# A change to a kernel

A Trainium2 kernel in raw Bass. Each change is traced through the code before it is run; then its result is given, and at the end why.

## The inputs

From the reference program:

~~~python
kernel_name = 'mk_macaron_d2_jaxref_r4_19f759'
~~~

The reference program's inputs, by name, type and shape:

~~~text
L0_attn_hidden_states: float32 [2, 2048, 256]
L0_attn_Wq: float32 [256, 256]
L0_attn_bq: float32 [256]
L0_attn_Wk: float32 [256, 256]
L0_attn_bk: float32 [256]
L0_attn_Wv: float32 [256, 256]
L0_attn_bv: float32 [256]
L0_attn_W1: float32 [256, 256]
L0_attn_b1: float32 [256]
L0_attn_W2: float32 [256, 16]
L0_attn_b2: float32 [16]
L0_ffn_wg: float32 [256, 8]
L0_ffn_W: float32 [8, 256, 256]
L0_ffn_b: float32 [8, 256]
L1_attn_W_in: float32 [256, 256]
L1_attn_b_in: float32 [256]
L1_attn_W_out: float32 [256, 256]
L1_attn_b_out: float32 [256]
L1_attn_decay: float32 []
L1_attn_mix: float32 []
L1_ffn_Wg: float32 [256, 8]
L1_ffn_bg: float32 [8]
L1_ffn_W1: float32 [8, 256, 256]
L1_ffn_b1: float32 [8, 256]
L1_ffn_W2: float32 [8, 256, 256]
L1_ffn_b2: float32 [8, 256]
~~~

## The kernel

This version passes the check below. Parts that the changes do not touch are left out, as marked.

~~~python
from collections import namedtuple
import numpy as np
import concourse.bass as bass
from concourse import mybir
ALU = mybir.AluOpType
ACT = mybir.ActivationFunctionType
AX_X = mybir.AxisListType.X
F32 = mybir.dt.float32
BF16 = mybir.dt.bfloat16
I32 = mybir.dt.int32
F32R = mybir.dt.float32r
P = 128
B, S = 2, 2048
D = 256
KD = D // P
T = B * S
NT = T // P
TB = S // P
E = 8
CAP = T // E
NJ0 = T // P
NJ1 = 40
RW = D + 3
REGION = T + P
SPARE = E * REGION
GROUP = 8
NG = NT // GROUP
CUTS = ((0, 4), (4, 8), (8, 16), (16, 24), (24, 32))
H = 16
DH = D // H
BANK = 512
LN_EPS = 1e-5
STD_EPS = 1e-6
NORM_MIN = 1e-4
VC = 2 * DH + 2
VP = 3 * VC
RING = 6
LAG = 2
COLUMNS = 4
RING_X = 5
QPB = 4
ACT_KT = (1, 3, 5, 7, 9, 11, 13)
DVE_KT = tuple(t for t in range(TB) if t not in ACT_KT)
TOGETHER = ((0, 3), (3, 6), (6, 9), (9, 12), (12, 15), (15, 16))
GH = 3
CONTEXT_KT = (4, 6, 8, 10, 12)
LN_ALL = ((0, 4), (4, 12), (12, 20), (20, 28), (28, 32))
LN_HALF = ((0, 4), (4, 8), (8, 12), (12, 16))
LN_REST = ((16, 20), (20, 24), (24, 28), (28, 32))
LN_BASE = {"route0": 0, "attn": 5, "route1": 13, "route2": 18, "mixer": 23, "route3": 28}
ADD_BASE = {"attn": 0, "route2": NT}
# ... lines 52 to 54 left out
    def __init__(self, eng, sem):
        self.eng, self.sem, self.n = eng, sem, 0
    def mark(self, ins):
        ins.then_inc(self.sem, 1)
        self.n += 1
        return self.n
    def until(self, n):
        self.eng.wait_ge(self.sem, n)
    def step(self, ins):
        self.until(self.mark(ins))
class Area:
    def __init__(self, nc, stage, at):
        self.nc, self.stage, self.at = nc, stage, at
    def take(self, name, shape, dt=F32):
        size = {F32: 4, F32R: 4, I32: 4, BF16: 2}[dt] * int(np.prod(shape[1:]))
        self.at = (self.at + 31) // 32 * 32
        t = self.nc.alloc_sbuf_tensor_at(self.stage + name, shape, dt, offset=self.at)
        self.at += size
        return t
def group_of(h):
    return next(i for i, (lo, hi) in enumerate(TOGETHER) if lo <= h < hi)
def cut_of(t):
    return next(i for i, (lo, hi) in enumerate(CUTS) if lo <= t < hi)
def tiles_of(ap):
    return ap.rearrange("(t p) d -> p t d", p=P)
SEMS = (
    "x_in0 x_in1 x_in2 x_in3 x_in4 gates_in biases_in bias_split bias_stored consts "
    "pe_step act_step dve_step pool_step stage_end "
    "stat std scale added "
    "xn turned xtr logit lt lgt chosen counted pos slot scattered tables pads_from padded gaps exps gate "
    "empty_made emptied slots_empty w0_in xs_in0 xs_in1 xs_in2 xs_in3 xs_in4 xs_turned xst expert ys "
    "back0 back1 back2 y0_zeroed empty_stored spares_stored y_in0 y_in1 y_in2 y_in3 y_in4 "
    "raw_in bparts_zero bparts_in bparts split_hi split_lo "
    "m_turned m_hi m_lo m_first m_hs m_hturned m_hhi m_hlo m_second m_ys "
    "att_in bqk_in at_xn at_turned at_xt w1_hi w1_lo mb proj hm mean row rows_t rows_hi rows hid gt score z zvar zstd "
    "zq zk zq_stored vmm vz zkt zqt qtm nkt ones_set kz_hi kz_rest kz_mid kz_third "
    "a_hi a_rest a_mid a_left a_third b_hi b_rest b_mid b_third held_mm held held_parts "
    "qb_in0 qb_in1 sign_d sign_a acc sum times_q nf n2 over ctx "
    "mix_in scal mix_xn mix_turned mix_xt mix_zero mix_edge mix_old mix_inp mix_h mix_ht mix_state mix_o mix_tmp mix_x"
).split()
Sems = namedtuple("Sems", SEMS)
def plan(nc, a, out):
    k = Names()
    k.nc, k.a, k.out = nc, a, out
    k.s = Sems(*[nc.alloc_semaphore(n) for n in SEMS])
    k.vs = Steps(nc.vector, k.s.dve_step)
    k.sc = Steps(nc.scalar, k.s.act_step)
    k.ps = Steps(nc.gpsimd, k.s.pool_step)
    dram = lambda name, rows, width: nc.dram_tensor(name, [rows, width], F32, kind="Internal").ap()
    k.empty0 = dram("moe0_empty_slots", T, RW)
    k.slots0 = dram("moe0_slots", SPARE, RW)
    k.slots1 = dram("moe1_slots", SPARE + (NJ1 - NT) * P, RW)
    k.y_rows = dram("expert_rows", T + NJ1 * P, D)
    k.bias_parts = nc.dram_tensor("bias_parts", [2, 3, E * D], F32, kind="Internal").ap()
    k.zq_rows = nc.dram_tensor("q_rows", [B * H, S], F32, kind="Internal").ap()
    k.by_slot = k.slots0.rearrange("(e r) d -> e r d", r=REGION)[:, 0:CAP, :]
    m = Area(nc, "", nc.sbuf_base)
    k.X = m.take("residual", [P, NT, D])
    k.XN = m.take("normed", [P, NT, RW])
    k.XTR = m.take("normed_T", [P, 3, 2, KD, P])
    k.LNR = k.XTR[:, :, :, :, :].rearrange("p r i k c -> p r i (k c)")
# ... lines 116 to 121 left out
    k.r_max, k.r_rank, k.r_den, k.r_gate, k.r_keep, k.r_slot = (
        m.take("r_" + n, [P, NT]) for n in ("max", "rank", "den", "gate", "keep", "slot"))
    k.SLOT = m.take("slot_of_token", [P, NT], I32)
    k.CE = m.take("tile_counts", [P, 4, E])
    k.LE = m.take("tile_cmp", [P, 3, NJ1, E])
    k.GAPS = k.LE[:, :, :, :].rearrange("p i j e -> p (i j e)")[:, 0:NT * E].rearrange("p (t e) -> p t e", t=NT)
    k.TJ = m.take("tile_f", [P, 4, NJ1])
    k.EXI = m.take("tile_columns", [P, NJ1], I32)
    k.ROWI = m.take("tile_row", [P, NJ1], I32)
    k.PADI = m.take("pad_rows", [P, E], I32)
    k.PAD = m.take("pad_source", [P, RW - 1 + E])
    k.IDENT = m.take("identity", [P, P])
    k.UTRI = m.take("upper_bf", [P, P], BF16)
    k.ONESB = m.take("ones_bf", [P, P], BF16)
    k.ONESF = m.take("ones_f", [P, P])
    k.ROWS3B = m.take("first_rows_bf", [P, P], BF16)
    k.MINUSB = m.take("minus_ones_bf", [P, P], BF16)
    k.MINUSI = m.take("minus_identity_bf", [P, P], BF16)
    k.EPS = m.take("eps", [P, 2])
    k.REV = m.take("rank_of_expert", [P, E])
    k.REGCOL = m.take("expert_region", [P, E])
    k.JROW = m.take("tile_spare_row", [P, 2, NJ1])
    k.M128 = m.take("tile_start", [P, NT])
    k.JCOL = m.take("tile_index", [P, NJ1])
    k.WG = [m.take("wg0", [P, KD, E]), m.take("wg1", [P, KD, E])]
    k.BG1 = m.take("bg1", [P, E])
    k.BIAS = m.take("top1_biases", [P, 2, E * D // P])
    k.BIAS3 = m.take("top1_bias_parts", [P, 2, 3, E * D // P], F32R)
    k.LAYER = m.take("rows_of_layer", [P, 2, P], F32R)
    k.LAYERF = k.LE[:, :, :, :].rearrange("p i j e -> p (i j e)")[:, 2 * NT * E:2 * NT * E + 2 * P].rearrange("p (n c) -> p n c", n=2)
    k.half = [nc.alloc_psum_tensor(f"banks{i}", [P, 4, BANK], F32) for i in range(2)]
    k.bank = [k.half[i // 4][:, i % 4, :] for i in range(8)]
    stages = m.at
    k.top0 = plan_moe0(Area(nc, "a_", stages), True)
    plan_attention(k, Area(nc, "b_", stages))
    w = Area(nc, "", stages)
    k.W_HI, k.W_LO = ([w.take(f"w{n + 1}_{side}", [P, KD, E * D], F32R) for n in range(2)] for side in ("hi", "lo"))
    k.B_RAW = Area(nc, "", w.at).take("bias_parts_raw", [P, E * D])
    k.B_PARTS = w.take("bias_parts_in", [P, E * D], F32R)
    k.top0 = [k.top0, plan_moe0(Area(nc, "c_", w.at), False)]
    k.top1 = [plan_moe1(Area(nc, "d_", w.at))]
    plan_mixer(k, Area(nc, "e_", w.at))
# ... lines 164 to 166 left out
    k.w_raw = {(n, c): raw[:, (KD * n + c) * E * D:(KD * n + c + 1) * E * D] for n in range(2) for c in range(KD)}
    return k
def plan_moe0(m, first):
    t = Names()
    t.LT = m.take("logits_T", [E, 3, 2 * P])
    t.WT = m.take("w0", [P, KD, E, D])
    t.BB = m.take("b0", [P, E, D])
    t.XS = m.take("rows", [P, RING_X, 2, RW])
    t.XST = m.take("rows_T", [P, 3, 2, KD, P])
    t.YS = m.take("expert_out", [P, 3, 2, D])
    t.EMPTY = m.take("empty", [P, NT, RW]) if first else None
    return t
def plan_moe1(m):
    t = Names()
    t.LT = m.take("logits_T", [E, 3, 2 * P])
    t.XST = m.take("rows_T", [P, 2, 3, 2, KD, P], F32R)
    t.HT = m.take("hidden_T", [P, 2, 3, 2, KD, P], F32R)
    t.XS = m.take("rows", [P, RING_X, 2, RW])
    t.HS = m.take("hidden", [P, 3, 2, D])
    t.YS = m.take("expert_out", [P, 3, 2, D])
    return t
# ... lines 188 to 241 left out
def plan_mixer(k, m):
    t = k.mx = Names()
    t.XT = m.take("x_T", [P, 2, KD, BANK + 1])
    t.OLD, t.INP, t.HT, t.STATE = (m.take(n, [P, 2, KD, BANK]) for n in ("old", "mixed", "h", "state"))
    t.WIN, t.WOUT = (m.take(n, [P, KD, D]) for n in ("w_in", "w_out"))
    t.BIN = m.take("b_in", [P, KD])
    t.BOUT = m.take("b_out", [P, D])
    t.SCAL = m.take("scalars", [P, 3])
    t.TMPO = m.take("out_tmp", [P, 2, 2, D])
def dve_add(k, stage, t):
    nc, s = k.nc, k.s
    dve_rows_in(k, {"attn": 1, "route2": 2}[stage], t)
    nc.vector.scalar_tensor_tensor(out=k.X[:, t, :], in0=k.XN[:, t, 0:D], scalar=k.r_gate[:, t:t + 1], in1=k.X[:, t, :],
                                   op0=ALU.mult, op1=ALU.add).then_inc(s.added, 1)
def dve_rows_in(k, n, t):
    s, c = k.s, cut_of(t)
    if t == CUTS[c][0]:
        k.nc.vector.wait_ge((s.y_in0, s.y_in1, s.y_in2, s.y_in3, s.y_in4)[c], 16 * n)
def dve_statistics(k, stage, n, lo, hi):
    nc, s = k.nc, k.s
# ... lines 262 to 288 left out
def act_deviation(k, n, lo, hi):
    k.nc.scalar.wait_ge(k.s.stat, n + 1)
    k.nc.scalar.activation(k.SD[:, lo:hi], k.MV[:, lo:hi, 1], ACT.Sqrt, bias=k.EPS[:, 0:1]).then_inc(k.s.std, 1)
def dve_scale(k, n, lo, hi):
    nc = k.nc
    nc.vector.wait_ge(k.s.std, n + 1)
    k.vs.step(nc.vector.reciprocal(k.RSTD[:, lo:hi], k.SD[:, lo:hi]))
    nc.vector.scalar_tensor_tensor(out=k.SHIFTS[:, lo:hi], in0=k.MV[:, lo:hi, 0], scalar=-1.0, in1=k.RSTD[:, lo:hi],
                                   op0=ALU.mult, op1=ALU.mult).then_inc(k.s.scale, 1)
def act_normalise(k, t, dst):
    return k.nc.scalar.activation(dst, k.X[:, t, :], ACT.Identity, bias=k.SHIFTS[:, t:t + 1], scale=k.RSTD[:, t:t + 1])
def moe1_at(r):
    return r - 2 if r >= 2 else None
def pe_route(k, r):
    nc, s = k.nc, k.s
    pairs, at, g0 = NT // 2, r * NT // 2, r * NG
# ... lines 305 to 350 left out
    pairs, at = NT // 2, r * NT // 2
# ... lines 352 to 385 left out
    pairs = NT // 2
# ... lines 387 to 405 left out
        k.vs.step(nc.vector.scalar_tensor_tensor(out=k.r_slot[:, :], in0=k.r_rank[:, :], scalar=float(REGION),
                                                 in1=k.r_slot[:, :], op0=ALU.mult, op1=ALU.add))
# ... lines 408 to 413 left out
    nc, s, step = k.nc, k.s, k.vs.step
    lo, hi = g * GROUP, (g + 1) * GROUP
# ... lines 416 to 434 left out
    before = k.bank[5][:, 0:E * (GROUP + 1)].rearrange("p (e t) -> p e t", e=E)
# ... lines 436 to 443 left out
def dve_tables(k):
    nc, s, step = k.nc, k.s, k.vs.step
    over_j = lambda ap: ap.unsqueeze(1).broadcast_to([P, NJ1, E])
    tile_j = k.JCOL[:, :].unsqueeze(2).broadcast_to([P, NJ1, E])
    CE, LE, TJ = k.CE, k.LE, k.TJ
# ... lines 449 to 468 left out
    step(nc.vector.tensor_tensor(TJ[:, 3, :], TJ[:, 3, :], k.JROW[:, 1, :], ALU.add))
    nc.vector.tensor_tensor(k.ROWI[:, :], TJ[:, 3, :], TJ[:, 2, :], ALU.add).then_inc(s.tables, 1)
def pool_route(k, r):
    nc, s = k.nc, k.s
    slots = k.slots0 if r < 2 else k.slots1
    number = k.XN[:, :, D:D + 1].bitcast(I32)[:, :, 0]
    if r == 1:
        nc.gpsimd.wait_ge(s.stage_end, 5 * 2)
        nc.gpsimd.memset(k.B_RAW[:, :], 0.0).then_inc(s.bparts_zero, 1)
        nc.gpsimd.wait_ge(s.slots_empty, 16)
    elif r == 2:
        nc.gpsimd.wait_ge(s.split_lo, 2 * KD)
    k.ps.step(nc.gpsimd.iota(number, pattern=[[P, NT]], base=0, channel_multiplier=1, allow_small_or_imprecise_dtypes=True))
    if r == 0:
        nc.gpsimd.wait_ge(s.emptied, 16 * E)
    for g in range(NG):
        lo, hi = g * GROUP, (g + 1) * GROUP
        nc.gpsimd.wait_ge(s.slot, r * NG + g + 1)
        nc.gpsimd.wait_ge(s.xn, r * NT + hi)
        nc.gpsimd.tensor_copy(k.XN[:, lo:hi, D + 1], k.MV[:, lo:hi, 0])
        k.ps.step(nc.gpsimd.tensor_copy(k.XN[:, lo:hi, D + 2], k.SD[:, lo:hi]))
        for t in range(lo, hi):
            nc.gpsimd.indirect_dma_start(out=slots, out_offset=bass.IndirectOffsetOnAxis(ap=k.SLOT[:, t:t + 1], axis=0),
                                         in_=k.XN[:, t, :], in_offset=None).then_inc(s.scattered, 16)
def sp_moe0(k, r):
    nc, s, t = k.nc, k.s, k.top0[r]
    nc.sync.wait_ge(s.emptied, 16 * E)
    if r:
        nc.sync.wait_ge(s.stage_end, 5 * 2)
    for c in range(KD):
        nc.sync.dma_start(t.WT[:, c, :, :], k.a["w0t"][:, c * P:(c + 1) * P, :].rearrange("e p f -> p e f")).then_inc(s.w0_in, 16)
    nc.sync.dma_start(t.BB[:, :, :], k.a["b0"].partition_broadcast(P)).then_inc(s.w0_in, 16)
    if r == 0:
        nc.sync.dma_start(tiles_of(k.y_rows[0:T, :]), t.EMPTY[:, :, 0:D]).then_inc(s.y0_zeroed, 16)
        for n in range(2):
            nc.sync.wait_ge(s.bias_split, n + 1)
            nc.sync.dma_start(k.bias_parts[n].rearrange("i (p c) -> p i c", p=P), k.BIAS3[:, n, :, :].bitcast(F32)).then_inc(s.bias_stored, 16)
    nc.sync.wait_ge(s.scattered, 16 * NT * (r + 1))
    xs_in = (s.xs_in0, s.xs_in1, s.xs_in2, s.xs_in3, s.xs_in4)
    back = (s.back0, s.back1, s.back2)
    pairs = NJ0 // 2
    for n in range(-3, pairs):
        j = n + 3
        if j < pairs:
            if j >= RING_X:
                nc.sync.wait_ge(back[(j - RING_X) % 3], back_count(r, j - RING_X))
            e, row = 2 * j * P // CAP, 2 * j * P % CAP
            nc.sync.dma_start(t.XS[:, j % RING_X, :, :], tiles_of(k.by_slot[e, row:row + 2 * P, :])).then_inc(xs_in[j % RING_X], 16)
        if r == 1 and n >= 0 and n % 3 == 1 and n // 3 < 2 * KD:
            layer, c = divmod(n // 3, KD)
            if n // 3:
                nc.sync.wait_ge(s.raw_in, 16 * (n // 3))
            nc.sync.dma_start(k.w_raw[layer, c].rearrange("p (e f) -> p e f", e=E),
                              k.a["w1" if layer == 0 else "w2"][:, c * P:(c + 1) * P, :].rearrange("e p f -> p e f")).then_inc(s.raw_in, 16)
            if c == 0:
                nc.sync.wait_ge(s.bparts_zero, 1)
                nc.sync.dma_start(k.B_RAW[3 * layer:3 * layer + 3, :], k.bias_parts[layer]).then_inc(s.bparts_in, 16)
        if r == 0 and n >= 0 and n % 2:
            cut = slice(n // 2 * NT * 2 // pairs, (n // 2 + 1) * NT * 2 // pairs)
            nc.sync.dma_start(tiles_of(k.empty0)[:, cut, :], t.EMPTY[:, cut, :]).then_inc(s.empty_stored, 16)
            if n == 1:
                nc.sync.dma_start(tiles_of(k.slots1[SPARE:SPARE + (NJ1 - NT) * P, :]),
                                  t.EMPTY[:, E:E + NJ1 - NT, :]).then_inc(s.spares_stored, 16)
    sp_rows_back(k, r)
    if r == 0:
        nc.sync.wait_ge(s.empty_stored, 16 * (pairs // 2))
        nc.sync.wait_ge(s.spares_stored, 16)
        nc.sync.wait_ge(s.bias_stored, 32)
def back_count(m, j):
    before = sum(len(range(j % 3, n // 2, 3)) for n in (NJ0, NJ0, NJ1, NJ1)[:m])
    return 32 * (before + j // 3 + 1)
def back_all(m):
    return [back_count(m, max(j for j in range((NJ0, NJ0, NJ1, NJ1)[m] // 2) if j % 3 == i)) for i in range(3)]
def sp_rows_back(k, m):
    nc, s = k.nc, k.s
    for sem, n in zip((s.back0, s.back1, s.back2), back_all(m)):
        nc.sync.wait_ge(sem, n)
    if m == 1:
        nc.sync.wait_ge(s.split_lo, 2 * KD)
    to = k.X if m == 2 else k.XN[:, :, 0:D]
    for sem, (lo, hi) in zip((s.y_in0, s.y_in1, s.y_in2, s.y_in3, s.y_in4), CUTS):
        nc.sync.dma_start(to[:, lo:hi, :], tiles_of(k.y_rows[lo * P:hi * P, :])).then_inc(sem, 16)
def pe_moe0(k, r):
    nc, s, t = k.nc, k.s, k.top0[r]
    xs_in = (s.xs_in0, s.xs_in1, s.xs_in2, s.xs_in3, s.xs_in4)
    pairs, at = NJ0 // 2, r * NJ0 // 2
    for n in range(-1, pairs):
        j = n + 1
        if j < pairs:
            nc.tensor.wait_ge(xs_in[j % RING_X], xs_count(r, j))
            if j >= 3:
                nc.tensor.wait_ge(s.xst, at + j - 2)
            for i in range(2):
                for c in range(KD):
                    ins = nc.tensor.transpose(k.bank[j % 3][:, (2 * i + c) * P:(2 * i + c + 1) * P],
                                              t.XS[:, j % RING_X, i, c * P:(c + 1) * P], k.IDENT[:, :])
            ins.then_inc(s.xs_turned, 1)
        if n >= 0:
            e = 2 * n // (CAP // P)
            if n == 0:
                nc.tensor.wait_ge(s.w0_in, 48 * (r + 1))
            nc.tensor.wait_ge(s.xst, at + n + 1)
            if n >= 3:
                nc.tensor.wait_ge(s.ys, at + n - 2)
            for i in range(2):
                for c in range(KD):
                    ins = nc.tensor.matmul(k.bank[3 + n % 3][:, i * D:(i + 1) * D], t.XST[:, n % 3, i, c, :], t.WT[:, c, e, :],
                                           start=(c == 0), stop=(c == KD - 1))
            ins.then_inc(s.expert, 1)
def xs_count(m, j):
    before = 16 * sum(len(range(j % RING_X, NJ0 // 2, RING_X)) for _ in range(min(m, 2)))
    before += 32 * sum(len(range(j % RING_X, NJ1 // 2, RING_X)) for _ in range(max(m - 2, 0)))
    return before + (16 if m < 2 else 32) * (j // RING_X + 1)
def act_moe0(k, r):
    nc, s, t = k.nc, k.s, k.top0[r]
    pairs, at = NJ0 // 2, r * NJ0 // 2
    for n in range(-1, pairs):
        j = n + 1
        if j < pairs:
            nc.scalar.wait_ge(s.xs_turned, at + j + 1)
            if j >= 3:
                nc.scalar.wait_ge(s.expert, at + j - 2)
            nc.scalar.activation(t.XST[:, j % 3, :, :, :].rearrange("p i k c -> p (i k c)"), k.bank[j % 3][:, :],
                                 ACT.Copy).then_inc(s.xst, 1)
        if r == 1 and n > 1 and n % 3 == 1 and n // 3 - 1 < 2 * KD:
            part = n // 3 - 1
            layer, c = divmod(part, KD)
            nc.scalar.wait_ge(s.raw_in, 16 * (part + 1))
            nc.scalar.activation(k.W_HI[layer][:, c, :], k.w_raw[layer, c], ACT.Copy).then_inc(s.split_hi, 1)
        if r == 1 and n == pairs - 1:
            nc.scalar.wait_ge(s.bparts_in, 32)
            nc.scalar.activation(k.B_PARTS[:, :], k.B_RAW[:, :], ACT.Copy).then_inc(s.bparts, 1)
def dve_moe0(k, r):
    nc, s, t = k.nc, k.s, k.top0[r]
    back = (s.back0, s.back1, s.back2)
    pairs, at = NJ0 // 2, r * NJ0 // 2
    nc.vector.wait_ge(s.w0_in, 48 * (r + 1))
    for n in range(pairs):
        nc.vector.wait_ge(s.expert, at + n + 1)
        if n >= 3:
            nc.vector.wait_ge(back[n % 3], back_count(r, n - 3))
        nc.vector.tensor_tensor(t.YS[:, n % 3, :, :], k.bank[3 + n % 3][:, :].rearrange("p (i f) -> p i f", i=2),
                                t.BB[:, 2 * n // (CAP // P), :].unsqueeze(1).broadcast_to([P, 2, D]), ALU.add).then_inc(s.ys, 1)
        if r == 1 and n > 1 and n % 3 == 1 and n // 3 - 1 < 2 * KD:
            part = n // 3 - 1
            layer, c = divmod(part, KD)
            nc.vector.wait_ge(s.split_hi, part + 1)
            nc.vector.tensor_tensor(k.W_LO[layer][:, c, :], k.w_raw[layer, c], k.W_HI[layer][:, c, :].bitcast(F32),
                                    ALU.subtract).then_inc(s.split_lo, 1)
def pool_moe0(k, r):
    nc, s, t = k.nc, k.s, k.top0[r]
    xs_in = (s.xs_in0, s.xs_in1, s.xs_in2, s.xs_in3, s.xs_in4)
    pairs, at = NJ0 // 2, r * NJ0 // 2
    if r == 0:
        nc.gpsimd.wait_ge(s.biases_in, 32)
        for n in range(2):
            for i in range(3):
                ins = nc.gpsimd.tensor_copy(k.BIAS3[:, n, i, :], k.BIAS[:, n, :])
                if i == 2:
                    ins.then_inc(s.bias_split, 1)
                    continue
                k.ps.step(ins)
                k.ps.step(nc.gpsimd.tensor_tensor(k.BIAS[:, n, :], k.BIAS[:, n, :], k.BIAS3[:, n, i, :].bitcast(F32), ALU.subtract))
        nc.gpsimd.wait_ge(s.y0_zeroed, 16)
    else:
        for sem in (s.y_in0, s.y_in1, s.y_in2, s.y_in3, s.y_in4):
            nc.gpsimd.wait_ge(sem, 16)
    for n in range(pairs):
        nc.gpsimd.wait_ge(xs_in[n % RING_X], xs_count(r, n))
        nc.gpsimd.wait_ge(s.ys, at + n + 1)
        pool_rows_back(k, t, n, k.y_rows)
def pool_rows_back(k, t, n, to):
    nc, s = k.nc, k.s
    back = (s.back0, s.back1, s.back2)
    for i in range(2):
        nc.gpsimd.indirect_dma_start(
            out=to, out_offset=bass.IndirectOffsetOnAxis(ap=t.XS[:, n % RING_X, i, D:D + 1].bitcast(I32), axis=0),
            in_=t.YS[:, n % 3, i, :], in_offset=None).then_inc(back[n % 3], 16)
def sp_moe1(k, m):
# ... lines 648 to 651 left out
    for e in range(E):
        row = nc.sync.value_load(k.PADI[0:1, e:e + 1], min_val=0, max_val=SPARE - P)
        nc.sync.dma_start(k.slots1[bass.ds(row, P), :], k.PAD[:, e:e + RW]).then_inc(s.padded, 16)
    nc.sync.wait_ge(s.tables, m + 1)
    nc.sync.wait_ge(s.scattered, 16 * NT * (m + 3))
    nc.sync.wait_ge(s.padded, 16 * E * (m + 1))
    nc.sync.wait_ge(s.stage_end, 5 * (3, 5)[m])
    for j in range(NJ1 // 2):
        if j >= RING_X:
            nc.sync.wait_ge(back[(j - RING_X) % 3], back_count(m + 2, j - RING_X))
        for i in range(2):
            row = nc.sync.value_load(k.ROWI[0:1, 2 * j + i:2 * j + i + 1], min_val=0, max_val=SPARE + (NJ1 - NT - 1) * P)
            nc.sync.dma_start(t.XS[:, j % RING_X, i, :], k.slots1[bass.ds(row, P), :]).then_inc(xs_in[j % RING_X], 16)
    if m == 0:
        sp_rows_back(k, 2)
def pe_moe1(k, m):
    nc, s, t = k.nc, k.s, k.top1[m]
    xs_in = (s.xs_in0, s.xs_in1, s.xs_in2, s.xs_in3, s.xs_in4)
    pairs, at = NJ1 // 2, m * NJ1 // 2
    column = {}
    nc.tensor.wait_ge(s.split_lo, 2 * KD)
    nc.tensor.wait_ge(s.bparts, 1)
    nc.tensor.wait_ge(s.tables, m + 1)
    for n in range(pairs + 4):
# ... lines 676 to 703 left out
        if 0 <= j < pairs:
# ... lines 705 to 711 left out
            ins.then_inc(s.m_turned, 1)
def pe_layer(k, bank, SRC, layer, j, column):
    nc, r = k.nc, j % 3
    for i in range(2):
# ... lines 716 to 727 left out
    pairs, at = NJ1 // 2, m * NJ1 // 2
# ... lines 729 to 755 left out
    pairs, at = NJ1 // 2, m * NJ1 // 2
# ... lines 757 to 783 left out
def pool_moe1(k, m):
    nc, s, t = k.nc, k.s, k.top1[m]
    xs_in = (s.xs_in0, s.xs_in1, s.xs_in2, s.xs_in3, s.xs_in4)
    pairs, at = NJ1 // 2, m * NJ1 // 2
    for sem in (s.y_in0, s.y_in1, s.y_in2, s.y_in3, s.y_in4):
        nc.gpsimd.wait_ge(sem, 32)
    for n in range(pairs):
        nc.gpsimd.wait_ge(xs_in[n % RING_X], xs_count(m + 2, n))
        nc.gpsimd.wait_ge(s.m_ys, at + n + 1)
        pool_rows_back(k, t, n, k.out if m else k.y_rows)
def sp_attention(k):
    nc, s, t, a = k.nc, k.s, k.at, k.a
    nc.sync.wait_ge(s.stage_end, 5)
    for n in ("wq", "wk", "wv", "wp1"):
        nc.sync.dma_start(t.W[n], a[n].rearrange("(k p) n -> p k n", p=P)).then_inc(s.att_in, 16)
    nc.sync.dma_start(t.WP2[:, :, :], a["wp2"].rearrange("(k p) n -> p k n", p=P)).then_inc(s.att_in, 16)
    nc.sync.dma_start(t.BP1[:, :], a["bp1"]).then_inc(s.att_in, 16)
    nc.sync.dma_start(t.BP2[:, :], a["bp2"]).then_inc(s.att_in, 16)
    nc.sync.dma_start(t.BVB[:, :], a["bv"].partition_broadcast(P)).then_inc(s.att_in, 16)
    for batch in range(B):
        if batch == 0:
            for n, name in enumerate(("bq", "bk")):
                nc.sync.dma_start(t.BQK[0][:, n, :], a[name].partition_broadcast(P)).then_inc(s.bqk_in, 16)
        nc.sync.wait_ge(s.zq, batch + 1)
        nc.sync.dma_start(k.zq_rows[batch * H:(batch + 1) * H, :], t.Z[:, 0, :]).then_inc(s.zq_stored, 16)
        if batch == 0:
            nc.sync.dma_start(k.by_slot, k.empty0.rearrange("(e r) d -> e r d", e=E)).then_inc(s.slots_empty, 16)
            nc.sync.wait_ge(s.added, ADD_BASE["attn"] + NT)
            for n, name in enumerate(("bq", "bk")):
                nc.sync.dma_start(t.BQK[1][:, n, :], a[name].partition_broadcast(P)).then_inc(s.bqk_in, 16)
        for h in range(H):
            hh = batch * H + h
            if h == 0:
                nc.sync.wait_ge(s.zq_stored, 16 * (batch + 1))
                nc.sync.wait_ge(s.zqt, batch + 1)
            if h >= 2:
                nc.sync.wait_ge(s.sign_d, len(DVE_KT) * (hh - 1))
                nc.sync.wait_ge(s.sign_a, len(ACT_KT) * (hh - 1))
            nc.sync.dma_start(t.QB[:, hh % 2, :], k.zq_rows[hh, :].partition_broadcast(P)).then_inc((s.qb_in0, s.qb_in1)[hh % 2], 16)
def pe_turn_pair(k, pair, bank):
    nc, s = k.nc, k.s
    nc.tensor.wait_ge(s.at_xn, 2 * pair + 2)
    for i in range(2):
        for c in range(KD):
            ins = nc.tensor.transpose(k.bank[bank][:, (2 * c + i) * P:(2 * c + i + 1) * P],
                                      k.LNR[:, pair % 3, i, c * P:(c + 1) * P], k.IDENT[:, :])
    ins.then_inc(s.at_turned, 1)
def act_take_pair(k, pair, bank):
    nc, s, t = k.nc, k.s, k.at
    batch, at = divmod(2 * pair * P, S)
    nc.scalar.wait_ge(s.at_turned, pair + 1)
    nc.scalar.activation(t.XT[batch][:, :, at:at + 2 * P], k.bank[bank][:, :].rearrange("p (k c) -> p k c", k=KD),
                         ACT.Copy).then_inc(s.at_xt, 1)
def act_norm_pair(k, pair):
    nc, s = k.nc, k.s
    nc.scalar.wait_ge(s.scale, LN_BASE["attn"] + len(LN_HALF) + (pair - TB // 2) // 2 + 1)
    nc.scalar.wait_ge(s.at_turned, pair - 2)
    for i in range(2):
        act_normalise(k, 2 * pair + i, k.LNR[:, pair % 3, i, :]).then_inc(s.at_xn, 1)
def reached(pair):
    return ((KD - 1) * S + 2 * (pair + 1) * P) // RW + 1
def pe_attention(k):
    nc, s, t = k.nc, k.s, k.at
    for pair in range(TB // 2):
        if pair >= 4:
            nc.tensor.wait_ge(s.at_xt, pair - 3)
        pe_turn_pair(k, pair, pair % 4)
    for batch in range(B):
        pe_prepare(k, batch)
        for h in range(H):
            pe_head(k, batch, h)
# ... lines 855 to 923 left out
PAIRS = TB // 2
def value_columns(t, p, product, part):
    at = part * VC + (DH + 1 if product else 0)
    return t.VOP[:, 2 * p:2 * p + 2, :, at:at + DH]
def value_bank(k, p):
    return k.bank[(0, 1, 2, 3, 5, 6, 7)[p % 7]]
# ... lines 930 to 956 left out
def pe_value(k, batch, p):
    nc, s, t = k.nc, k.s, k.at
    for i in range(2):
        tile = 2 * p + i
        for c in range(KD):
            nc.tensor.matmul(value_bank(k, p)[:, i * D:(i + 1) * D], t.XT[batch][:, c, tile * P:(tile + 1) * P], t.W["wv"][:, c, :],
                             start=(i == 0 and c == 0), stop=False)
    nc.tensor.matmul(value_bank(k, p)[:, :].rearrange("p (i d) -> p i d", i=2), k.ROWS3B[:, :],
                     t.ROWP.unsqueeze(1).broadcast_to([P, 2, D]), start=False, stop=True).then_inc(s.vmm, 1)
def pe_held(k, batch):
    nc, s, t = k.nc, k.s, k.at
    nc.tensor.wait_ge(s.nkt, batch + 1)
    nc.tensor.wait_ge(s.qtm, batch + 1)
    split = lambda ap, lo, hi: ap.rearrange("p h (m e) -> p h m e", e=DH + 1)[:, :, :, lo:hi]
    for tiles, lo, hi, ones in ((ACT_KT, 0, DH, k.ONESB), (DVE_KT, DH, DH + 1, k.MINUSB)):
        for tile in tiles:
            for b in range(4):
                ins = nc.tensor.matmul(split(k.bank[4 + b][:, 0:4 * VP].rearrange("p (h c) -> p h c", h=4), lo, hi), ones[:, :],
                                       split(t.VOP[:, tile, 4 * b:4 * b + 4, :], lo, hi),
                                       start=(tile == ACT_KT[0]), stop=(tile == DVE_KT[-1]))
    ins.then_inc(s.held_mm, 1)
def pe_head(k, batch, h):
# ... lines 979 to 991 left out
    for kt in range(TB):
# ... lines 993 to 998 left out
        if kt in ACT_KT:
            nc.tensor.wait_ge(s.sign_a, len(ACT_KT) * hh + ACT_KT.index(kt) + 1)
        else:
            nc.tensor.wait_ge(s.sign_d, len(DVE_KT) * hh + DVE_KT.index(kt) + 1)
        for qt in range(TB):
            ins = nc.tensor.matmul(banks[qt // QPB][:, qt % QPB * VP:(qt % QPB + 1) * VP],
# ... lines 1005 to 1043 left out
def act_prepare(k, batch):
# ... lines 1045 to 1065 left out
    for n in range(PAIRS + 1):
# ... lines 1067 to 1078 left out
        if n >= 1:
            act_product(k, batch, n - 1, 1)
            act_part(k, batch, n - 1, 2)
def act_part(k, batch, p, part):
    nc, s, t = k.nc, k.s, k.at
    left, taken = ((s.vmm, s.a_hi), (s.a_rest, s.a_mid), (s.a_left, s.a_third))[part]
    rest = t.VR[:, p % 4, :] if part == 1 else value_bank(k, p)[:, :]
    nc.scalar.wait_ge(left, PAIRS * batch + p + 1)
    nc.scalar.activation(value_columns(t, p, False, part), rest.rearrange("p (t h d) -> p t h d", t=2, h=H), ACT.Copy).then_inc(taken, 1)
def act_product(k, batch, p, part):
    nc, s, t = k.nc, k.s, k.at
    left, taken = ((s.vz, s.b_hi), (s.b_rest, s.b_mid))[part]
    nc.scalar.wait_ge(left, PAIRS * batch + p + 1)
    nc.scalar.activation(value_columns(t, p, True, part), t.VZ[:, p, :].rearrange("p (t h d) -> p t h d", t=2, h=H),
                         ACT.Copy).then_inc(taken, 1)
def act_sign(k, hh, kt):
    nc, s, t = k.nc, k.s, k.at
    g = hh * TB + kt
    if kt == ACT_KT[0]:
        nc.scalar.wait_ge((s.qb_in0, s.qb_in1)[hh % 2], 16 * (hh // 2 + 1))
        if hh % H == 0:
            nc.scalar.wait_ge(s.b_third, PAIRS * (hh // H + 1))
        if hh % H == 0:
            nc.scalar.wait_ge(s.nkt, hh // H + 1)
    if g >= RING:
        nc.scalar.wait_ge(s.acc, g - RING + 1)
    nc.scalar.activation(t.SG[:, g % RING, :], t.QB[:, hh % 2, :], ACT.Sign, bias=t.NKT[:, kt, hh % H:hh % H + 1]).then_inc(s.sign_a, 1)
# ... lines 1106 to 1133 left out
        for step in range(len(CONTEXT_KT)):
            dve_context(k, batch, len(TOGETHER) - 1, step)
def dve_prepare(k, batch):
    nc, s, t, step = k.nc, k.s, k.at, k.vs.step
# ... lines 1138 to 1224 left out
def dve_held(k, batch):
    nc, s, t, step = k.nc, k.s, k.at, k.vs.step
    part = lambda i: t.HELD3[:, :, i * VC:(i + 1) * VC]
    nc.vector.wait_ge(s.held_mm, batch + 1)
    nc.vector.tensor_reduce(t.HELD[:, :, :].rearrange("p (b i) c -> p b i c", i=4),
                            k.half[1][:, :, 0:4 * VP].rearrange("p b (i n c) -> p b i c n", i=4, n=3), AX_X, ALU.add).then_inc(s.held, 1)
    nc.vector.wait_ge(s.held, batch + 1)
    step(nc.vector.tensor_scalar(part(0), t.HELD[:, :, :], 1.0 / P, None, ALU.mult))
    step(nc.vector.scalar_tensor_tensor(out=t.HELD[:, :, :], in0=t.HELD[:, :, :], scalar=1.0 / P, in1=part(0),
                                        op0=ALU.mult, op1=ALU.subtract))
    step(nc.vector.tensor_copy(part(1), t.HELD[:, :, :]))
    nc.vector.tensor_tensor(part(2), t.HELD[:, :, :], part(1), ALU.subtract).then_inc(s.held_parts, 1)
def dve_row(k):
    nc, s, t, step = k.nc, k.s, k.at, k.vs.step
# ... lines 1239 to 1246 left out
    step(nc.vector.scalar_tensor_tensor(out=row, in0=parts[:, 1, :], scalar=k.IDENT[:, 1:2], in1=row, op0=ALU.mult, op1=ALU.add))
    nc.vector.scalar_tensor_tensor(out=rows, in0=parts[:, 2, :], scalar=k.IDENT[:, 2:3], in1=row, op0=ALU.mult,
                                   op1=ALU.add).then_inc(s.row, 1)
def dve_rest(k, n):
    n1 = LN_BASE["attn"] + len(LN_HALF)
    if n % 2 == 0 and 2 <= n <= 8:
        dve_scale(k, n1 + n // 2 - 1, *LN_REST[n // 2 - 1])
    if n % 2 and n < 8:
        dve_statistics(k, "attn", n1 + n // 2, *LN_REST[n // 2])
def dve_sign(k, hh, kt):
    nc, s, t = k.nc, k.s, k.at
    g = hh * TB + kt
    if kt == DVE_KT[0]:
        nc.vector.wait_ge((s.qb_in0, s.qb_in1)[hh % 2], 16 * (hh // 2 + 1))
        if hh % H == 0:
            nc.vector.wait_ge(s.a_left, PAIRS * (hh // H + 1))
    if g >= RING:
        nc.vector.wait_ge(s.acc, g - RING + 1)
    nc.vector.tensor_scalar(t.SG[:, g % RING, :], t.QB[:, hh % 2, :], t.KTM[:, kt, hh % H:hh % H + 1], 2.0, ALU.is_gt,
                            ALU.mult).then_inc(s.sign_d, 1)
def dve_sum(k, hh):
    nc, s, t = k.nc, k.s, k.at
    batch, h = divmod(hh, H)
    group = group_of(h)
    g = batch * len(TOGETHER) + group
    parts = k.half[hh % 2][:, :, 0:QPB * VP].rearrange("p b (i n c) -> p b i c n", i=QPB, n=3)
    nc.vector.wait_ge(s.acc, TB * (hh + 1))
    if h == TOGETHER[group][0] and g:
        nc.vector.wait_ge(s.ctx, g)
    nc.vector.tensor_reduce(t.A[:, h - TOGETHER[group][0], :, :].rearrange("p (b i) c -> p b i c", i=QPB), parts, AX_X,
                            ALU.add).then_inc(s.sum, 1)
def dve_context(k, batch, group, step):
    nc, s, t = k.nc, k.s, k.at
    lo, hi = TOGETHER[group]
# ... lines 1281 to 1301 left out
def pool_attention(k):
    nc, s, t = k.nc, k.s, k.at
    nc.gpsimd.wait_ge(s.stage_end, 5)
    for batch in range(B):
        if batch == 0:
            nc.gpsimd.wait_ge(s.added, ADD_BASE["attn"] + NT)
        nc.gpsimd.wait_ge(s.rows_t, 16 * (batch + 1))
        nc.gpsimd.memset(t.VOP[:, :, :, DH], 1.0)
        nc.gpsimd.memset(t.VOP[:, :, :, VC + DH], 0.0)
        nc.gpsimd.memset(t.VOP[:, :, :, 2 * VC + DH], 0.0).then_inc(s.ones_set, 1)
NC = T // BANK
NCB = S // BANK
# ... lines 1314 to 1449 left out
def pool_mixer(k):
    nc, s, t = k.nc, k.s, k.mx
    nc.gpsimd.wait_ge(s.mix_in, 16 * 6)
    nc.gpsimd.tensor_scalar(t.SCAL[:, 2:3], t.SCAL[:, 1:2], -1.0, 1.0, ALU.mult, ALU.add).then_inc(s.scal, 1)
    nc.gpsimd.memset(t.XT[:, 0, :, 0], 0.0).then_inc(s.mix_zero, 1)
    for o in range(NT // 2):
        if o == 2 * (NCB - 2):
            nc.gpsimd.wait_ge(s.mix_inp, NCB - 1)
            nc.gpsimd.memset(t.XT[:, 0, :, 0], 0.0).then_inc(s.mix_zero, 1)
        nc.gpsimd.wait_ge(s.mix_tmp, o + 1)
        nc.gpsimd.tensor_tensor(k.X[:, 2 * o:2 * o + 2, :], k.X[:, 2 * o:2 * o + 2, :], t.TMPO[:, o % 2, :, :],
                                ALU.add).then_inc(s.mix_x, 1)
def sp_program(k):
    nc, s, a = k.nc, k.s, k.a
    nc.sync.dma_start(k.X[:, 0:CUTS[0][1], :], tiles_of(a["x"])[:, 0:CUTS[0][1], :]).then_inc(s.x_in0, 16)
    for n in range(2):
        nc.sync.dma_start(k.WG[n][:, :, :], a[f"wg{n}"].rearrange("(k p) e -> p k e", p=P)).then_inc(s.gates_in, 16)
    nc.sync.dma_start(k.BG1[:, :], a["bg1"].partition_broadcast(P)).then_inc(s.gates_in, 16)
    for sem, (lo, hi) in zip((s.x_in1, s.x_in2, s.x_in3, s.x_in4), CUTS[1:]):
        nc.sync.dma_start(k.X[:, lo:hi, :], tiles_of(a["x"])[:, lo:hi, :]).then_inc(sem, 16)
    for n, name in enumerate(("b1", "b2")):
        nc.sync.dma_start(k.BIAS[:, n, :], a[name].rearrange("o (p c) -> p (o c)", p=P)).then_inc(s.biases_in, 16)
    nc.sync.wait_ge(s.empty_made, 1)
    for e in range(E):
        nc.sync.dma_start(tiles_of(k.by_slot[e]), k.top0[0].EMPTY[:, e * CAP // P:(e + 1) * CAP // P, :]).then_inc(s.emptied, 16)
    sp_moe0(k, 0)
    nc.sync.nop().then_inc(s.stage_end, 1)
    sp_attention(k)
    nc.sync.wait_ge(s.slots_empty, 16)
    nc.sync.nop().then_inc(s.stage_end, 1)
    sp_moe0(k, 1)
    nc.sync.nop().then_inc(s.stage_end, 1)
    sp_moe1(k, 0)
    nc.sync.nop().then_inc(s.stage_end, 1)
    nc.sync.wait_ge(s.stage_end, 5 * 4)
    nc.sync.nop().then_inc(s.stage_end, 1)
    sp_moe1(k, 1)
    for sem, n in zip((s.back0, s.back1, s.back2), back_all(3)):
        nc.sync.wait_ge(sem, n)
def pe_program(k):
# ... lines 1490 to 1534 left out
    nc.vector.drain().then_inc(s.stage_end, 1)
    dve_mixer(k)
    nc.vector.drain().then_inc(s.stage_end, 1)
    dve_route(k, 3)
    dve_moe1(k, 1)
def pool_program(k):
    nc, s = k.nc, k.s
    io = lambda ap, pat, base, cm: nc.gpsimd.iota(ap, pattern=pat, base=base, channel_multiplier=cm,
                                                  allow_small_or_imprecise_dtypes=True)
    nc.gpsimd.memset(k.IDENT[:, :], 0.0)
    nc.gpsimd.memset(k.UTRI[:, :], 1.0)
    nc.gpsimd.memset(k.ONESB[:, :], 1.0)
    nc.gpsimd.memset(k.ONESF[:, :], 1.0)
    nc.gpsimd.memset(k.MINUSB[:, :], -1.0)
    nc.gpsimd.memset(k.LAYERF[:, :, :], 1.0)
    nc.gpsimd.memset(k.EPS[:, 0:1], LN_EPS)
    nc.gpsimd.memset(k.EPS[:, 1:2], STD_EPS)
    nc.gpsimd.memset(k.PAD[:, :], 0.0)
    k.ps.step(nc.gpsimd.memset(k.CHOSEN[:, :, :], 0.0))
    nc.gpsimd.affine_select(out=k.IDENT[:, :], in_=k.IDENT[:, :], compare_op=ALU.not_equal, fill=1.0, base=0,
                            pattern=[[-1, P]], channel_multiplier=1)
    nc.gpsimd.affine_select(out=k.UTRI[:, :], in_=k.UTRI[:, :], compare_op=ALU.is_ge, fill=0.0, base=-1,
                            pattern=[[1, P]], channel_multiplier=-1)
    nc.gpsimd.affine_select(out=k.LAYERF[:, 0, :], in_=k.LAYERF[:, 0, :], compare_op=ALU.is_ge, fill=0.0, base=2,
                            pattern=[[0, P]], channel_multiplier=-1)
    k.ps.step(nc.gpsimd.affine_select(out=k.LAYERF[:, 1, :], in_=k.LAYERF[:, 1, :], compare_op=ALU.is_ge, fill=0.0, base=-3,
                                      pattern=[[0, P]], channel_multiplier=1))
    k.ps.step(nc.gpsimd.affine_select(out=k.LAYERF[:, 1, :], in_=k.LAYERF[:, 1, :], compare_op=ALU.is_ge, fill=0.0, base=5,
                                      pattern=[[0, P]], channel_multiplier=-1))
    nc.gpsimd.tensor_copy(k.LAYER[:, :, :], k.LAYERF[:, :, :])
    nc.gpsimd.tensor_copy(k.ROWS3B[:, :], k.LAYERF[:, 0, :])
    nc.gpsimd.tensor_scalar(k.MINUSI[:, :], k.IDENT[:, :], -1.0, None, ALU.mult)
    io(k.REV[:, :], [[-1, E]], E, 0)
    io(k.M128[:, :], [[P, NT]], 0, 0)
    io(k.REGCOL[:, :], [[REGION, E]], 0, 0)
    io(k.PAD[:, D:D + E].bitcast(I32), [[P, E]], T, 1)
    io(k.JCOL[:, :], [[1, NJ1]], 0, 0)
    io(k.JROW[:, 1, :], [[P, NJ1]], SPARE - NT * P, 0)
    io(k.JROW[:, 0, :], [[P, NJ1]], 0, 0).then_inc(s.consts, 1)
    EMPTY = k.top0[0].EMPTY
    k.ps.step(nc.gpsimd.memset(EMPTY[:, :, :], 0.0))
    io(EMPTY[:, :, D:D + 1].bitcast(I32)[:, :, 0], [[P, NT]], T, 1).then_inc(s.empty_made, 1)
    pool_route(k, 0)
    pool_moe0(k, 0)
    for sem, n in zip((s.back0, s.back1, s.back2), back_all(0)):
        nc.gpsimd.wait_ge(sem, n)
    nc.gpsimd.drain().then_inc(s.stage_end, 1)
    pool_attention(k)
    nc.gpsimd.drain().then_inc(s.stage_end, 1)
    pool_route(k, 1)
    pool_moe0(k, 1)
    for sem, n in zip((s.back0, s.back1, s.back2), back_all(1)):
        nc.gpsimd.wait_ge(sem, n)
    nc.gpsimd.drain().then_inc(s.stage_end, 1)
    pool_route(k, 2)
    pool_moe1(k, 0)
    for sem, n in zip((s.back0, s.back1, s.back2), back_all(2)):
        nc.gpsimd.wait_ge(sem, n)
    nc.gpsimd.drain().then_inc(s.stage_end, 1)
# ... lines 1594 to 1597 left out
def program(nc, a, out):
    k = plan(nc, a, out)
    sp_program(k)
    pool_program(k)
    dve_program(k)
    act_program(k)
    pe_program(k)
def kernel(**inputs):
# ... lines 1606 to 1624 left out
    aps = {n: nc.dram_tensor("in_" + n, v.shape, mybir.dt.from_np(v.dtype), kind="ExternalInput").ap()
           for n, v in arrays.items()}
    out = nc.dram_tensor("out_tokens", [T + NJ1 * P, D], F32, kind="ExternalOutput").ap()
# ... lines 1628 to 1631 left out
~~~

## The check

Each version is built for the chip and then run in the instruction-level simulator with its race detector on. The run must end, and the outputs must be finite and agree with the reference within bounds. A version can fail by a data race, a semaphore race, a deadlock, NaN or inf, wrong values, a read of memory that it has not written, or a refusal by the build. The simulator fills memory that was never written with NaN and refuses most reads of bytes that still belong to an earlier tile.

## Change 1, to the kernel above

~~~diff
--- before.py
+++ after.py
@@ -82,8 +82,8 @@
     "pe_step act_step dve_step pool_step stage_end "
     "stat std scale added "
     "xn turned xtr logit lt lgt chosen counted pos slot scattered tables pads_from padded gaps exps gate "
-    "empty_made emptied slots_empty w0_in xs_in0 xs_in1 xs_in2 xs_in3 xs_in4 xs_turned xst expert ys "
-    "back0 back1 back2 y0_zeroed empty_stored spares_stored y_in0 y_in1 y_in2 y_in3 y_in4 "
+    "numbers_made empty_made emptied slots_empty w0_in xs_in0 xs_in1 xs_in2 xs_in3 xs_in4 xs_turned xst expert ys "
+    "back0 back1 back2 y0_zeroed spares_stored y_in0 y_in1 y_in2 y_in3 y_in4 "
     "raw_in bparts_zero bparts_in bparts split_hi split_lo "
     "m_turned m_hi m_lo m_first m_hs m_hturned m_hhi m_hlo m_second m_ys "
     "att_in bqk_in at_xn at_turned at_xt w1_hi w1_lo mb proj hm mean row rows_t rows_hi rows hid gt score z zvar zstd "
@@ -101,7 +101,6 @@
     k.sc = Steps(nc.scalar, k.s.act_step)
     k.ps = Steps(nc.gpsimd, k.s.pool_step)
     dram = lambda name, rows, width: nc.dram_tensor(name, [rows, width], F32, kind="Internal").ap()
-    k.empty0 = dram("moe0_empty_slots", T, RW)
     k.slots0 = dram("moe0_slots", SPARE, RW)
     k.slots1 = dram("moe1_slots", SPARE + (NJ1 - NT) * P, RW)
     k.y_rows = dram("expert_rows", T + NJ1 * P, D)
@@ -138,6 +137,7 @@
     k.MINUSB = m.take("minus_ones_bf", [P, P], BF16)
     k.MINUSI = m.take("minus_identity_bf", [P, P], BF16)
     k.EPS = m.take("eps", [P, 2])
+    k.NUMBER = m.take("empty_slots_rows", [P, NT, RW - D], I32)
     k.REV = m.take("rank_of_expert", [P, E])
     k.REGCOL = m.take("expert_region", [P, E])
     k.JROW = m.take("tile_spare_row", [P, 2, NJ1])
@@ -475,7 +475,7 @@
     if r == 1:
         nc.gpsimd.wait_ge(s.stage_end, 5 * 2)
         nc.gpsimd.memset(k.B_RAW[:, :], 0.0).then_inc(s.bparts_zero, 1)
-        nc.gpsimd.wait_ge(s.slots_empty, 16)
+        nc.gpsimd.wait_ge(s.slots_empty, 16 * E)
     elif r == 2:
         nc.gpsimd.wait_ge(s.split_lo, 2 * KD)
     k.ps.step(nc.gpsimd.iota(number, pattern=[[P, NT]], base=0, channel_multiplier=1, allow_small_or_imprecise_dtypes=True))
@@ -490,16 +490,22 @@
         for t in range(lo, hi):
             nc.gpsimd.indirect_dma_start(out=slots, out_offset=bass.IndirectOffsetOnAxis(ap=k.SLOT[:, t:t + 1], axis=0),
                                          in_=k.XN[:, t, :], in_offset=None).then_inc(s.scattered, 16)
+def sp_empty(k):
+    for e in range(E):
+        k.nc.sync.dma_start(tiles_of(k.by_slot[e])[:, :, D:RW],
+                            k.NUMBER[:, e * CAP // P:(e + 1) * CAP // P, :].bitcast(F32)).then_inc(k.s.slots_empty, 16)
 def sp_moe0(k, r):
     nc, s, t = k.nc, k.s, k.top0[r]
-    nc.sync.wait_ge(s.emptied, 16 * E)
     if r:
         nc.sync.wait_ge(s.stage_end, 5 * 2)
+    else:
+        nc.sync.wait_ge(s.emptied, 16 * E)
     for c in range(KD):
         nc.sync.dma_start(t.WT[:, c, :, :], k.a["w0t"][:, c * P:(c + 1) * P, :].rearrange("e p f -> p e f")).then_inc(s.w0_in, 16)
     nc.sync.dma_start(t.BB[:, :, :], k.a["b0"].partition_broadcast(P)).then_inc(s.w0_in, 16)
     if r == 0:
         nc.sync.dma_start(tiles_of(k.y_rows[0:T, :]), t.EMPTY[:, :, 0:D]).then_inc(s.y0_zeroed, 16)
+        nc.sync.dma_start(tiles_of(k.slots1[SPARE:SPARE + (NJ1 - NT) * P, :]), t.EMPTY[:, E:E + NJ1 - NT, :]).then_inc(s.spares_stored, 16)
         for n in range(2):
             nc.sync.wait_ge(s.bias_split, n + 1)
             nc.sync.dma_start(k.bias_parts[n].rearrange("i (p c) -> p i c", p=P), k.BIAS3[:, n, :, :].bitcast(F32)).then_inc(s.bias_stored, 16)
@@ -514,24 +520,8 @@
                 nc.sync.wait_ge(back[(j - RING_X) % 3], back_count(r, j - RING_X))
             e, row = 2 * j * P // CAP, 2 * j * P % CAP
             nc.sync.dma_start(t.XS[:, j % RING_X, :, :], tiles_of(k.by_slot[e, row:row + 2 * P, :])).then_inc(xs_in[j % RING_X], 16)
-        if r == 1 and n >= 0 and n % 3 == 1 and n // 3 < 2 * KD:
-            layer, c = divmod(n // 3, KD)
-            if n // 3:
-                nc.sync.wait_ge(s.raw_in, 16 * (n // 3))
-            nc.sync.dma_start(k.w_raw[layer, c].rearrange("p (e f) -> p e f", e=E),
-                              k.a["w1" if layer == 0 else "w2"][:, c * P:(c + 1) * P, :].rearrange("e p f -> p e f")).then_inc(s.raw_in, 16)
-            if c == 0:
-                nc.sync.wait_ge(s.bparts_zero, 1)
-                nc.sync.dma_start(k.B_RAW[3 * layer:3 * layer + 3, :], k.bias_parts[layer]).then_inc(s.bparts_in, 16)
-        if r == 0 and n >= 0 and n % 2:
-            cut = slice(n // 2 * NT * 2 // pairs, (n // 2 + 1) * NT * 2 // pairs)
-            nc.sync.dma_start(tiles_of(k.empty0)[:, cut, :], t.EMPTY[:, cut, :]).then_inc(s.empty_stored, 16)
-            if n == 1:
-                nc.sync.dma_start(tiles_of(k.slots1[SPARE:SPARE + (NJ1 - NT) * P, :]),
-                                  t.EMPTY[:, E:E + NJ1 - NT, :]).then_inc(s.spares_stored, 16)
     sp_rows_back(k, r)
     if r == 0:
-        nc.sync.wait_ge(s.empty_stored, 16 * (pairs // 2))
         nc.sync.wait_ge(s.spares_stored, 16)
         nc.sync.wait_ge(s.bias_stored, 32)
 def back_count(m, j):
@@ -582,7 +572,11 @@
 def act_moe0(k, r):
     nc, s, t = k.nc, k.s, k.top0[r]
     pairs, at = NJ0 // 2, r * NJ0 // 2
+    if r:
+        nc.scalar.wait_ge(s.scattered, 16 * NT * 2)
     for n in range(-1, pairs):
+        if r == 1 and n in (0, 2, 5, 8):
+            act_weights_in(k, (0, 2, 5, 8).index(n))
         j = n + 1
         if j < pairs:
             nc.scalar.wait_ge(s.xs_turned, at + j + 1)
@@ -598,6 +592,14 @@
         if r == 1 and n == pairs - 1:
             nc.scalar.wait_ge(s.bparts_in, 32)
             nc.scalar.activation(k.B_PARTS[:, :], k.B_RAW[:, :], ACT.Copy).then_inc(s.bparts, 1)
+def act_weights_in(k, piece):
+    nc, s = k.nc, k.s
+    layer, c = divmod(piece, KD)
+    nc.scalar.dma_start(k.w_raw[layer, c].rearrange("p (e f) -> p e f", e=E),
+                        k.a["w1" if layer == 0 else "w2"][:, c * P:(c + 1) * P, :].rearrange("e p f -> p e f")).then_inc(s.raw_in, 16)
+    if c == 0:
+        nc.scalar.wait_ge(s.bparts_zero, 1)
+        nc.scalar.dma_start(k.B_RAW[3 * layer:3 * layer + 3, :], k.bias_parts[layer]).then_inc(s.bparts_in, 16)
 def dve_moe0(k, r):
     nc, s, t = k.nc, k.s, k.top0[r]
     back = (s.back0, s.back1, s.back2)
@@ -807,7 +809,8 @@
         nc.sync.wait_ge(s.zq, batch + 1)
         nc.sync.dma_start(k.zq_rows[batch * H:(batch + 1) * H, :], t.Z[:, 0, :]).then_inc(s.zq_stored, 16)
         if batch == 0:
-            nc.sync.dma_start(k.by_slot, k.empty0.rearrange("(e r) d -> e r d", e=E)).then_inc(s.slots_empty, 16)
+            nc.sync.wait_ge(s.numbers_made, 1)
+            sp_empty(k)
             nc.sync.wait_ge(s.added, ADD_BASE["attn"] + NT)
             for n, name in enumerate(("bq", "bk")):
                 nc.sync.dma_start(t.BQK[1][:, n, :], a[name].partition_broadcast(P)).then_inc(s.bqk_in, 16)
@@ -1466,16 +1469,17 @@
         nc.sync.dma_start(k.WG[n][:, :, :], a[f"wg{n}"].rearrange("(k p) e -> p k e", p=P)).then_inc(s.gates_in, 16)
     nc.sync.dma_start(k.BG1[:, :], a["bg1"].partition_broadcast(P)).then_inc(s.gates_in, 16)
     for sem, (lo, hi) in zip((s.x_in1, s.x_in2, s.x_in3, s.x_in4), CUTS[1:]):
+        if lo == NT // 2:
+            nc.sync.wait_ge(s.empty_made, 1)
+            for e in range(E):
+                nc.sync.dma_start(tiles_of(k.by_slot[e]), k.top0[0].EMPTY[:, e * CAP // P:(e + 1) * CAP // P, :]).then_inc(s.emptied, 16)
         nc.sync.dma_start(k.X[:, lo:hi, :], tiles_of(a["x"])[:, lo:hi, :]).then_inc(sem, 16)
     for n, name in enumerate(("b1", "b2")):
         nc.sync.dma_start(k.BIAS[:, n, :], a[name].rearrange("o (p c) -> p (o c)", p=P)).then_inc(s.biases_in, 16)
-    nc.sync.wait_ge(s.empty_made, 1)
-    for e in range(E):
-        nc.sync.dma_start(tiles_of(k.by_slot[e]), k.top0[0].EMPTY[:, e * CAP // P:(e + 1) * CAP // P, :]).then_inc(s.emptied, 16)
     sp_moe0(k, 0)
     nc.sync.nop().then_inc(s.stage_end, 1)
     sp_attention(k)
-    nc.sync.wait_ge(s.slots_empty, 16)
+    nc.sync.wait_ge(s.slots_empty, 16 * E)
     nc.sync.nop().then_inc(s.stage_end, 1)
     sp_moe0(k, 1)
     nc.sync.nop().then_inc(s.stage_end, 1)
@@ -1541,6 +1545,11 @@
     nc, s = k.nc, k.s
     io = lambda ap, pat, base, cm: nc.gpsimd.iota(ap, pattern=pat, base=base, channel_multiplier=cm,
                                                   allow_small_or_imprecise_dtypes=True)
+    EMPTY = k.top0[0].EMPTY
+    k.ps.step(nc.gpsimd.memset(EMPTY[:, :, :], 0.0))
+    io(EMPTY[:, :, D:D + 1].bitcast(I32)[:, :, 0], [[P, NT]], T, 1).then_inc(s.empty_made, 1)
+    k.ps.step(nc.gpsimd.memset(k.NUMBER[:, :, :], 0))
+    io(k.NUMBER[:, :, 0], [[P, NT]], T, 1).then_inc(s.numbers_made, 1)
     nc.gpsimd.memset(k.IDENT[:, :], 0.0)
     nc.gpsimd.memset(k.UTRI[:, :], 1.0)
     nc.gpsimd.memset(k.ONESB[:, :], 1.0)
@@ -1571,9 +1580,6 @@
     io(k.JCOL[:, :], [[1, NJ1]], 0, 0)
     io(k.JROW[:, 1, :], [[P, NJ1]], SPARE - NT * P, 0)
     io(k.JROW[:, 0, :], [[P, NJ1]], 0, 0).then_inc(s.consts, 1)
-    EMPTY = k.top0[0].EMPTY
-    k.ps.step(nc.gpsimd.memset(EMPTY[:, :, :], 0.0))
-    io(EMPTY[:, :, D:D + 1].bitcast(I32)[:, :, 0], [[P, NT]], T, 1).then_inc(s.empty_made, 1)
     pool_route(k, 0)
     pool_moe0(k, 0)
     for sem, n in zip((s.back0, s.back1, s.back2), back_all(0)):
~~~

### Trace

1. The hunks, in order.
- SEMS: `numbers_made` is added and `empty_stored` removed, so the count is unchanged.
- `plan`: DRAM `empty0` is removed; SBUF `NUMBER` [P, 32, 3] I32 is added.
- `pool_route`: the r=1 wait on `slots_empty` becomes 16 * E = 128.
- `sp_empty` is new: eight DMAs from `NUMBER` to columns D:RW of `slots0`.
- `sp_moe0`: the `emptied` wait applies only at r=0. The spare-row store moves up. The weight and bias-part loads and the `empty0` stores are removed, with their waits.
- `act_moe0`: an initial wait `scattered` >= 1024, and calls of `act_weights_in` at n = 0, 2, 5, 8.
- `act_weights_in` is new: DMAs on the ACT queue into `w_raw` and `B_RAW`, incrementing `raw_in` and `bparts_in`.
- `sp_attention`: a wait on `numbers_made`, then `sp_empty`.
- `sp_program`: the empty-slot DMAs move ahead of x tiles 16 and up, and the final count becomes 128.
- `pool_program`: the EMPTY setup moves to the front and the NUMBER setup is added.

2. Does anything use the removed names? The two printed uses of `empty_stored` and the three of `empty0` are deleted. `NUMBER` takes 32*3*4 = 384 bytes per partition. The total cannot be formed, because `plan_attention` and lines 116 to 121 are left out; growth is small.

3. Is `NUMBER` ready before SP reads it? Pool does `k.ps.step(memset(k.NUMBER, 0))`, which waits for the memset, then the iota increments `numbers_made`. SP has `wait_ge(s.numbers_made, 1)` before `sp_empty`. Tile 0 holds T+p and tile 31 holds T+31*128+p, the same pattern as EMPTY's column D. The memset covers columns 1 and 2. `.bitcast(F32)` keeps the 4-byte width on both sides. The operands match in shape: e=0 takes tiles 0:4 and e=7 takes 28:32, each [P, 4, 3], against `tiles_of(by_slot[e])[:, :, D:RW]`, also [P, 4, 3] for CAP=512.

4. Could stale columns 0:D in `slots0` spoil values or be unwritten? The eight initial DMAs write all RW columns of each expert's 512 rows, and Pool waits `emptied` >= 128 before the route-0 scatters. In round 1, a slot nobody fills holds an old finite row, but its number points at row T or above in `y_rows`. `sp_rows_back` reads only rows 0 to T-1. The stale data never reaches a token.

5. Is `sp_empty` ordered after the round-0 slot reads and before the round-1 scatters? Each XS load increments `xs_in`. `pool_rows_back` follows the `xs_in` wait, and SP waits for all `back` counts in `sp_rows_back(k, 0)`. So the reads are over. Afterwards Pool r=1 waits `slots_empty` 128, which all eight DMAs must complete to reach. Round 0's scatters were finished by `scattered` >= 512. Ordered on both sides.

6. Startup: can SP block? `CUTS[1:]` has lows 4, 8, 16, 24, and NT // 2 = 16 matches once. SP then waits `empty_made`, which Pool produces first, with no input needed. `emptied` gets 8*16 = 128. Pool's iota over column D comes after the stepped memset. `k.ps.step` counts itself, so moving the calls does not break the numbers. No cycle appears.

7. Spare store moved: its source is `t.EMPTY[:, 8:16, :]`, 8 tiles, and its destination is (40-32)*128 rows, also 8 tiles. SP still waits `spares_stored` 16 before the stage ends. `bias_stored` 32 also remains. Dropping the `emptied` wait at r=1 loses nothing, since the semaphore already stood at 128 in round 0.

8. Who reads the bytes under `w_raw` before ACT's loads? Its definition (`raw`, lines 164 to 166) is left out. The wait on `split_lo` before XN is reloaded suggests that it lies over XN. ACT waits `scattered` >= 16*32*2 = 1024 before the first load, the same count SP waits at r=1. For `B_RAW`, `bparts_zero` is signalled by the memset and waited at pieces 0 and 2. Pool signals it early in `pool_route(k, 1)`, after `stage_end` 10, which also covers the SP nop that follows `bias_stored`. `bparts_in` is waited only at its full 32 with two DMAs, so no partial count is read there.

9. Waits that left with the removed SP block: `if n // 3: nc.sync.wait_ge(s.raw_in, 16 * (n // 3))`. In the old code piece 1 was issued only after `raw_in` was 16, piece 2 after 32 and piece 3 after 48. One piece was in flight at a time. The new `act_weights_in` has no wait on `raw_in`.

10. Does another ACT instruction supply that wait? Run the ACT loop at r=1, pairs = 16:
- n=-1: take pair 0; no load.
- n=0: issue piece 0, +16 on completion.
- n=1: the split guard needs n > 1; no `raw_in` wait.
- n=2: issue piece 1, +16 on the same `raw_in`. ACT's waits so far are `xs_turned`, `expert` and `bparts_zero`, none tied to piece 0's landing.
- n=4: part = 0; ACT waits `raw_in` >= 16, then reads `w_raw[0, 0]` for W_HI.

At n=4 two DMAs may be in flight, worth 32 together. A count of 16 can be made of, say, ten increments of piece 0 and six of piece 1. The Trainium skill, in "DMA: Bandwidth & Descriptors", states that the engines of a DMA finish independently and completion is not FIFO per issuing engine. It warns that two in-flight DMAs on one semaphore let the earlier threshold pass before the earlier data has landed. Sharing the ACT queue supplies no order.

11. Middle and last trips. n=5 issues piece 2, after the wait for 16 only. n=7 waits 32 with up to 48 issued. n=8 issues piece 3. n=10 waits 48 with 64 issued. n=13 waits 64, the full total, and is sound. Three of the four waits can be met by different increments, and the read of `w_raw[0, 0]` at n=4 is not ordered behind piece 0's write.

12. Could the time between n=0 and n=4 excuse it? Piece 0 would probably have landed, but elapsed time is no ordering edge. The passing code gives overlapping loads separate semaphores (`x_in0..4`, `xs_in0..4`, `y_in0..4`), and the printed shared ones are waited at full totals or refilled after a wait. This agrees with the finding without being its ground.

13. Weighing. The slot refill, startup order and spare store close. The `raw_in` hazard exists in the program order on every schedule and is first met at n=4 of round 1 in `act_moe0`. Values might come out right by timing, but the race detector judges the ordering. The same hole is a potential data race on `w_raw`; the ambiguous wait itself is the nearer description. The forecast is a semaphore race on `raw_in`.

Verdict before the run: it fails with a semaphore race (chance of passing: 8 in 100).

### Result

The version failed with a semaphore race.

~~~text
SemaphoreRace: Activation (I-7572) waits for semaphore $160 raw_in >= 16, which can be met by Activation (I-7554) (incremented it to 16) and also by Activation (I-7561) (incremented it to 32): on hardware the wait may pass after either.
~~~

## Trying a fix

Step 10 found this fault: the ACT wait `raw_in` >= 16 at n=4 can be met by piece 0 (incremented to 16) or piece 1 (incremented to 32). Step 9 names the lost guard. `act_weights_in` needs it before each later piece, which also cures step 11's waits for 32 and 48.

~~~diff
--- before.py
+++ after.py
@@ -596,4 +596,6 @@
     nc, s = k.nc, k.s
     layer, c = divmod(piece, KD)
+    if piece:
+        nc.scalar.wait_ge(s.raw_in, 16 * piece)
     nc.scalar.dma_start(k.w_raw[layer, c].rearrange("p (e f) -> p e f", e=E),
                         k.a["w1" if layer == 0 else "w2"][:, c * P:(c + 1) * P, :].rearrange("e p f -> p e f")).then_inc(s.raw_in, 16)
~~~

Pieces 1, 2 and 3 are issued only after `raw_in` reaches 16, 32 and 48, so each piece's increments follow all earlier ones and every split wait has one meaning. The new waits need only DMAs already issued by ACT, so no cycle arises. No memory or total count changes. `bparts_in` is waited only at its full 32. The remaining risk is a later fault hidden by this one, such as a data race over the left-out `raw` region. Chance of passing: 88 in 100.

The patched version passed the check.

The patched version passed, so the run confirms the ordering of `raw_in` and shows no later fault behind it; it was not run on a chip. The patch cures the fault. It gives up overlap between the four weight loads, and ACT now stops at n = 2, 5 and 8 until the earlier piece has landed, ahead of that trip's XST copy. `bparts_in` needs no such wait, since it is read only at its full 32.

## Why change 1 failed

The rule that decides the case: for a wait for at least a count, an increment that it did not count is safe when ordered after the wait or after the increments that it counted. Piece 1's were ordered after neither. Before the change, the removed SP wait on `raw_in` kept one load in flight at a time. A chip can read `w_raw[0, 0]` too early and make a wrong `W_HI`.

The trace in hindsight. The forecast before the run was right, by the real cause: steps 9, 10 and 11 hold on the point that decides.

Step 10 is false in "ACT's waits so far are `xs_turned`, `expert` and `bparts_zero`". In this round the first `expert` wait is at j = 3, inside n = 2 but after piece 1 is issued, and `scattered` >= 1024 was waited before the loop. The conclusion stands, since none of these tracks piece 0.

Step 8 inferred from the printed `split_lo` wait that `w_raw` lies over XN; its definition is left out. The patched version keeps the refill of steps 4 and 5, the startup order of step 6 and the spare store of step 7, and the check accepts them.

To carry over. When DMA loads move to another queue, list the waits removed with the old issue code, and for each wait on a shared semaphore compare its threshold with every increment that may arrive before it passes. A load's increment that the threshold does not count must be ordered after that wait or after the increments that it counts; otherwise give the load its own semaphore or wait for the full total.
